# A change to a kernel

A Trainium2 kernel in raw Bass for eight cores. Each change is traced through the code before it is run; then its result is given, and at the end why.

## The inputs

From the reference program:

~~~python
kernel_name = 'mk_seq_postln_d1_jaxref_r4_db0c2b'
~~~

The reference program's inputs, by name, type and shape, before any split over the cores:

~~~text
L0_attn_hidden_states: float32 [2, 2048, 512]
L0_attn_Wq: float32 [512, 512]
L0_attn_bq: float32 [512]
L0_attn_Wk: float32 [256, 512]
L0_attn_bk: float32 [256]
L0_attn_Wv: float32 [256, 512]
L0_attn_bv: float32 [256]
L0_attn_Wo: float32 [512, 512]
L0_attn_bo: float32 [512]
L0_attn_rand_matrix: float32 [16, 32]
L0_ffn_gate_W_packed: int32 [4096, 256]
L0_ffn_gate_scales: float32 [4096, 16]
L0_ffn_up_W_packed: int32 [4096, 256]
L0_ffn_up_scales: float32 [4096, 16]
L0_ffn_down_W_packed: int32 [512, 2048]
L0_ffn_down_scales: float32 [512, 128]
~~~

## The kernel

This version passes the check below. Parts that the changes do not touch are left out, as marked.

~~~python
from contextlib import ExitStack
import concourse.bass as bass
from concourse import mybir
ALU = mybir.AluOpType
ACT = mybir.ActivationFunctionType
AX = mybir.AxisListType
F32 = mybir.dt.float32
F16 = mybir.dt.float16
I32 = mybir.dt.int32
U16 = mybir.dt.uint16
U8 = mybir.dt.uint8
F8 = mybir.dt.float8e5
P = 128
CORES = 8
HID = 512
# ... lines 16 to 18 left out
D = HID // HEADS
E = D // 2
# ... lines 21 to 24 left out
TB = TOKENS // CORES
QUARTERS = SEQ // TB
TT = TB // P
KT = HID // P
KVW = KV_HEADS * D
QKV = HID + 2 * KVW
HALF_HEADS = HEADS // 2
HALF_ROWS = TB // 2
QK_JOBS = (KVW + HID) // P
# ... lines 34 to 40 left out
UC = 512
# ... lines 42 to 44 left out
UW = 2 * UC
WBUF = UPC * 2 * UW
HALVES = ((0, 0), (0, 1), (1, 0))
W_SCALE = 256.0
# ... lines 49 to 51 left out
G_SCALE = X1_SCALE * FFN_SCALE
# ... lines 53 to 57 left out
ROUND = 1.5 * 2.0 ** 23
GELU_C = 0.7978845608028654
GELU_A = 0.044715
RSQRT_SEED = float(0x5F3759DF - (2 << 23) - (1 << 31))
WARM_UPS = 10
# ... lines 63 to 69 stand in the diff
C_SIGN = C_ONES4 + 2 * FIRST_HEADS - 4
C_BIAS = C_SIGN + 1
C_END = C_BIAS + QK_JOBS
S_SUM, S_MEAN, S_SQUARES, S_VAR, S_ROOT, S_STEP, S_DEV, S_VAR64, S_SHIFT, S_EPS, S_END = range(0, 44, 4)
BOTH = ((0, HALF_ROWS), (HALF_ROWS, TB))
HALF_TURNS_FROM = 0
TURNS = ([(0, nt, lo, hi) for lo, hi in BOTH for nt in range(NT)] +
# ... lines 77 to 80 left out
def downs_before(turn):
    return sum((hi - lo) // P for _, _, lo, hi in TURNS[:max(turn, 0)])
def last_turn(chunk, row=None):
    return max(t for t, (c, _, lo, hi) in enumerate(TURNS) if c == chunk and (row is None or lo <= row < hi))
def turn_that_held(turn):
    _, nt, lo, hi = TURNS[turn]
    return max((t for t in range(turn) if TURNS[t][1] == nt and TURNS[t][2] < hi and lo < TURNS[t][3]), default=-1)
def unit_of(chunk, kind, n):
    return chunk * UPC + UNIT_KINDS.index((kind, n))
def units_of_turn(turn):
    return UNIT_PLAN.get(turn, ())
class Own:
    def __init__(self, eng, sem):
        self.eng, self.sem, self.n = eng, sem, 0
    def tick(self, ins):
        ins.then_inc(self.sem, 1)
        self.n += 1
    def wait(self, but=0):
        self.eng.wait_ge(self.sem, self.n - but)
    def done(self, ins):
        self.tick(ins)
        self.wait()
def build(nc, xblk, x_rows, wqkv_d, wo_d, r_d, consts_d, bv_d, bo_d, table_d, codes_d, scales_d, out):
    with ExitStack() as ctx:
        def sb(name, cols, dt=F32):
            return ctx.enter_context(nc.sbuf_tensor(name, [P, cols], dt))
        def sem(name):
            return ctx.enter_context(nc.semaphore(name))
        def carve(t, off, cols, dt=F32):
            size = 2 if t.dtype == F16 else 4
            nbytes = cols * (2 if dt in (F16, U16) else 4)
            v = t[:, off // size:(off + nbytes) // size]
            return v if t.dtype == dt else v.bitcast(dt)
        WCOLS = QKV // 2
        PART = KT * WCOLS
        ZA = sb("zone_a", HALF_HEADS * KV_HEADS * TT * D)
        ZB = sb("zone_b", QK_JOBS * 3 * TB)
        ZC = sb("zone_c", 2 * 2 * PART, F16)
        ZD = sb("zone_d", 4 * HALF_HEADS * KV_HEADS * E)
        W0 = sb("weights_0", WBUF, F16)
        XT = sb("x_transposed", 2 * KT * TB, F16)
        WO = sb("wo_rows", KT * HID)
        XROWS = sb("rows", TT * HID)
        TAB = sb("rotary_table", 2 * TB)
        ANG = sb("angles", 512 + TT * KV_HEADS * E + HALF_HEADS * E)
        V = sb("values", TT * KVW)
        OT = sb("o_transposed", 2 * KT * P)
        CODES = sb("code_ring", 2 * UC, I32)
        SCL = sb("scale_ring", 2 * UC)
# ... lines 130 to 135 stand in the diff
                     ("turns", 2 * FIRST_HEADS * E))
        MISC = sb("misc", sum(n for _, n in misc_cols))
        part_of, at = {}, 0
        for name, n in misc_cols:
            part_of[name] = MISC[:, at:at + n]
# ... lines 141 to 149 left out
        wraw = carve(ZA, 0, 2 * PART).rearrange("p (c k n) -> p c k n", c=2, k=KT)
        xs = carve(ZA, 8 * PART, KT * TB).rearrange("p (k n) -> p k n", k=KT)
        ring32 = [carve(ZB, 8 * TB * k, 2 * TB) for k in range(QK_JOBS)]
        squares = carve(ZB, QK_JOBS * 8 * TB, QK_JOBS * TB).rearrange("p (s n) -> p s n", s=QK_JOBS)
        prod = [carve(z, 0, HALF_HEADS * KV_HEADS * TT * D).rearrange("p (h g t d) -> p h g t d", h=HALF_HEADS,
                                                                    g=KV_HEADS, t=TT) for z in (ZA, ZB)]
        weights = [W0[:, :], carve(ZA, 0, WBUF, F16), carve(ZB, 0, WBUF, F16)]
        wqkv = ZC[:, :].rearrange("p (c h k n) -> p c h k n", c=2, h=2, k=KT)
        zbuf = carve(ZC, 0, 2 * TB).rearrange("p (b n) -> p b n", b=2)
        gelu = carve(ZC, 8 * TB, 2 * TB).rearrange("p (b n) -> p b n", b=2)
        inter32 = carve(ZC, 16 * TB, 2 * TB).rearrange("p (b n) -> p b n", b=2)
        dif = ZD[:, :].rearrange("p (u n) -> p u n", u=4)
        inter = carve(ZD, 0, NT * 2 * TB, F16).rearrange("p (s h n) -> p s h n", s=NT, h=2)
        xt = XT[:, :].rearrange("p (h k n) -> p h k n", h=2, k=KT)
        wo = WO[:, :].rearrange("p (k n) -> p k n", k=KT)
        rows = XROWS[:, :].rearrange("p (t n) -> p t n", t=TT)
# ... lines 166 to 174 stand in the diff
            base = ((u % UPC) * 2 + half) * UW
            return weights[(u // UPC) % 3][:, base:base + UW]
        def hidden_weight(c, m, kt, half, nt):
            base = (kt % 2) * UC + (kt // 2 * 2 + m) * P
            return unit_weights(unit_of(c, "hidden", nt), half)[:, base:base + P]
        def down_weight(c, nt, half):
            return unit_weights(unit_of(c, "down", nt // 2), half)[:, (nt % 2) * UC:(nt % 2 + 1) * UC]
        def two(t, n, cols):
            return t[:, (n % 2) * cols:(n % 2 + 1) * cols]
        def by_nibble(v):
            return v.rearrange("p (n c) -> p n c", n=2)
        bank = [ctx.enter_context(nc.psum_tensor(f"bank{b}", [P, 512], F32))[:, :] for b in range(8)]
# ... lines 187 to 189 left out
        row_bank = bank[0:2] + bank[6:8]
        gate, up, down = bank[4:6], bank[2:4], row_bank
        x_loaded = [sem(f"x_loaded_{k}") for k in range(KT)]
        wraw_loaded = [[sem(f"wraw_loaded_{c}_{k}") for k in range(KT)] for c in range(2)]
        constants_loaded, table_loaded = sem("constants_loaded"), sem("table_loaded")
        biases_loaded = sem("out_biases_loaded")
        wo_loaded, rows_loaded, rows_biased = sem("wo_loaded"), sem("rows_loaded"), sem("rows_biased")
# ... lines 197 to 202 left out
        job_ready, rotated = sem("job_ready"), sem("rotated")
        value_ready, value_used = sem("value_ready"), sem("value_used")
# ... lines 205 to 207 left out
        feat_ready, feat_used = sem("feat_ready"), sem("feat_used")
        dif_ready, dif_ready_pool, dif_used = sem("dif_ready"), sem("dif_ready_pool"), sem("dif_used")
        pool_angles_ready = sem("pool_angles_ready")
        sin_ready, sin2_ready = sem("sin_ready"), sem("sin2_ready")
# ... lines 212 to 218 stand in the diff
        weight_hi, weight_lo = sem("weight_hi"), sem("weight_lo")
        gate_ready, up_ready = sem("gate_ready"), sem("up_ready")
        gate_squared, z_ready, tanh_ready = sem("gate_squared"), sem("z_ready"), sem("tanh_ready")
        inter_ready, inter_hi, inter_lo = sem("inter_ready"), sem("inter_hi"), sem("inter_lo")
        down_ready = sem("down_ready")
        mean_ready, spread_ready = sem("mean_ready"), sem("spread_ready")
# ... lines 225 to 231 stand in the diff
                eng.wait_ge(semaphore, value)
        def stat_of(base, of_rows):
            return stat[:, base + of_rows.start:base + of_rows.stop]
        def raw_score(u):
            if u in POOL_UNITS:
                return score[:, u, :]
            at = DVE_UNITS.index(u)
            return score_bank[:, at * PAIRS:(at + 1) * PAIRS]
        def product_operands(n):
# ... lines 241 to 243 left out
            heads = slice(quarter * (HALF_HEADS // 2), (quarter + 1) * (HALF_HEADS // 2))
# ... lines 245 to 248 left out
        def difference_operands(u, queries):
            shape = [P, HALF_HEADS, KV_HEADS, E]
            return (dif[:, u % 4, :].rearrange("p (h g e) -> p h g e", h=HALF_HEADS, g=KV_HEADS),
# ... lines 252 to 255 left out
        def products_by(pool, below):
            order = [n for step, n in (POOL_ORDER if pool else VECTOR_ORDER) if step == "product"]
            return max(i + 1 for i, n in enumerate(order) if n < below)
        @block.sync
        def _(sp):
# ... lines 261 to 268 left out
            def load_unit(u):
                ge(sp, c8_ready, u - 1)
                sp.dma_start(two(CODES, u, UC), codes_d[u]).then_inc(codes_loaded[u % 2], 16)
                ge(sp, w32_ready, u - 1)
                sp.dma_start(two(SCL, u, UC), scales_d[u]).then_inc(scales_loaded[u % 2], 16)
# ... lines 274 to 279 left out
            sp.dma_start(WO[:, :], wo_d).then_inc(wo_loaded, 16)
# ... lines 281 to 290 left out
        def _(pool):
            def x_low(k):
                pool.wait_ge(x_hi, k + 1)
                nc.gpsimd.tensor_tensor(xt[:, 1, k, :], xs[:, k, :], xt[:, 0, k, :], ALU.subtract).then_inc(x_lo, 1)
            def rows_bias(rt):
# ... lines 296 to 301 left out
            def product(n):
                rt, tt = divmod(n, TT)
                pool.wait_ge(score_ready, POOL_UNITS.index(rt // 2 * TT + tt) + 1)
                pool.wait_ge(value_used, tt // 2 + 1)
                to, scores, values = product_operands(n)
                nc.gpsimd.tensor_tensor(to, scores, values, ALU.mult).then_inc(prod_ready_pool, 1)
            def difference(u):
# ... lines 309 to 315 stand in the diff
        def _(act):
            def weights_high(c, k):
                act.wait_ge(wraw_loaded[c][k], 16)
                nc.scalar.activation(wqkv[:, c, 0, k, :], wraw[:, c, k, :], ACT.Copy, scale=W_SCALE).then_inc(wqkv_hi, 1)
            def square(k):
                act.wait_ge(job_ready, k + 1)
                nc.scalar.activation(squares[:, k, :], job[k], ACT.Square, bias=biases[:, k:k + 1]).then_inc(squared, 1)
            def root(half):
# ... lines 324 to 326 left out
            def sine(u):
# ... lines 328 to 330 left out
                    act.wait_ge(dif_ready, differences_by_vector(u + 1))
                nc.scalar.activation(dif[:, u % 4, :], dif[:, u % 4, :], ACT.Sin, scale=HALF_TURN).then_inc(sin_ready, 1)
                act.wait_ge(sin_ready, u + 1)
                nc.scalar.activation(dif[:, u % 4, :], dif[:, u % 4, :], ACT.Square).then_inc(sin2_ready, 1)
            def rescore(u):
# ... lines 336 to 345 stand in the diff
                                     ACT.Copy, scale=X1_SCALE).then_inc(x1_hi, 1)
            def narrow(u):
                act.wait_ge(codes_loaded[u % 2], 16 * (u // 2 + 1))
                ge(act, w32_ready, u - 1)
                nc.scalar.activation(two(C8, u, UC),
                                     two(CODES, u, UC).bitcast(U8).rearrange("p (n four) -> p n four", four=4)[:, :, 0],
                                     ACT.Copy).then_inc(c8_ready, 1)
            def weight_high(u):
                act.wait_ge(w32_ready, u + 1)
# ... lines 355 to 362 left out
                nc.scalar.activation(unit_weights(u, 0), two(W32, u, UW), ACT.Copy).then_inc(weight_hi, 1)
            def gate_square(t):
                _, _, lo, hi = TURNS[t]
                act.wait_ge(gate_ready, t + 1)
                ge(act, inter_ready, t - 1)
                nc.scalar.activation(zbuf[:, t % 2, lo:hi], gate[t % 2][:, lo:hi], ACT.Square,
                                     scale=GELU_A ** 0.5 / G_SCALE).then_inc(gate_squared, 1)
            def tanh(t):
                _, _, lo, hi = TURNS[t]
                act.wait_ge(z_ready, t + 1)
                nc.scalar.activation(zbuf[:, t % 2, lo:hi], zbuf[:, t % 2, lo:hi], ACT.Tanh,
                                     scale=GELU_C / G_SCALE).then_inc(tanh_ready, 1)
            def spread(n):
                norm, rt = divmod(n, TT)
                act.wait_ge(mean_ready, n + 1)
                nc.scalar.activation(row_bank[rt], rows[:, rt, :], ACT.Square, bias=stat[:, S_MEAN + rt:S_MEAN + rt + 1],
                                     accum_out=stat[:, S_SQUARES + rt:S_SQUARES + rt + 1]).then_inc(spread_ready, 1)
            def deviation(of_rows, norm):
                act.wait_ge(spread_ready, norm * TT + of_rows.stop)
                nc.scalar.activation(stat_of(S_DEV, of_rows), stat_of(S_SQUARES, of_rows), ACT.Sqrt,
                                     bias=stat[:, S_EPS:S_EPS + 1], scale=4.0 / HID).then_inc(deviation_ready, 1)
            def standardise_x1(rt):
                act.wait_ge(x1_shift_ready, 1)
                nc.scalar.activation(rows[:, rt, :], rows[:, rt, :], ACT.Identity, bias=stat[:, S_SHIFT + rt:S_SHIFT + rt + 1],
                                     scale=stat[:, S_ROOT + rt:S_ROOT + rt + 1]).then_inc(x1_ready, 1)
            def standardise(rt):
                act.wait_ge(shift_ready, rt // 2 + 1)
                nc.scalar.activation(rows[:, rt, :], rows[:, rt, :], ACT.Identity, bias=stat[:, S_SHIFT + rt:S_SHIFT + rt + 1],
                                     scale=stat[:, S_ROOT + rt:S_ROOT + rt + 1]).then_inc(out_shifted, 1)
            def inter_high(t):
                _, nt, lo, hi = TURNS[t]
                act.wait_ge(inter_ready, t + 1)
                ge(act, down_ready, downs_before(turn_that_held(t) + 1))
                nc.scalar.activation(inter[:, nt, 0, lo:hi], inter32[:, t % 2, lo:hi], ACT.Copy).then_inc(inter_hi, 1)
            for k in range(KT):
# ... lines 398 to 404 stand in the diff
                steps[step](n)
            for t in range(LAST):
                for step, n in SCALAR_EARLY.get(t, ()):
                    steps[step](n)
                units = units_of_turn(t)
                for u in units:
                    narrow(u)
# ... lines 412 to 415 left out
                for step, n in SCALAR_BETWEEN.get(t, ()):
                    steps[step](n)
# ... lines 418 to 427 left out
        def _(dve):
            own = Own(dve, own_sem)
            own_dq = Own(dve, own_dq_sem)
            def weights_low(c, k):
                dve.wait_ge(wqkv_hi, c * KT + k + 1)
                nc.vector.scalar_tensor_tensor(wqkv[:, c, 1, k, :], wraw[:, c, k, :], W_SCALE, wqkv[:, c, 0, k, :],
                                               ALU.mult, ALU.subtract).then_inc(wqkv_lo, 1)
            def prepare(_):
                dve.wait_ge(constants_loaded, 16 * 2)
                nc.vector.tensor_scalar(biases, cst[:, C_BIAS:C_END], W_SCALE, None, ALU.mult).then_inc(prepared, 1)
                nc.vector.tensor_scalar(rdir[:, 4 * E:], rdir[:, 4 * E:], cst[:, C_SIGN:C_SIGN + 1], None,
                                        ALU.mult).then_inc(prepared, 1)
                dve.wait_ge(prepared, 2)
            def rotate(k):
# ... lines 442 to 444 left out
                for c in range(2):
                    last = nc.vector.scalar_tensor_tensor(ring32[k][:, c * TB:(c + 1) * TB], job[k], biases[:, k:k + 1],
                                                          tab[:, c, :], ALU.add, ALU.mult)
                last.then_inc(rotated, 1)
            def value(pair):
                if pair == 0:
                    dve.wait_ge(biases_loaded, 16 * 2)
                dve.wait_ge(value_ready, pair + 1)
                nc.vector.scalar_tensor_tensor(
                    val[:, 2 * pair:2 * pair + 2, :], value_bank[pair].rearrange("p (t n) -> p t n", t=2), 1.0 / W_SCALE,
                    bv.unsqueeze(1).to_broadcast([P, 2, KVW]), ALU.mult, ALU.add).then_inc(value_used, 1)
            def norm_inverse(half):
                dve.wait_ge(norm_turned, half + 1)
                r = norms[half]
                own.done(nc.vector.tensor_scalar(
                    r, norm_bank[:, 0:TT * heads_of(half)].rearrange("p (t n) -> p t n", t=TT),
                    NORM_EPS * W_SCALE, TWO_PI, ALU.max, ALU.mult))
                nc.vector.reciprocal(r, r).then_inc(norm_used, 1)
            def normalise(n):
                half, tiles = (0, slice(2 * n, 2 * n + 2)) if n < 2 else (1, slice(0, TT))
# ... lines 465 to 469 left out
                own.done(nc.vector.tensor_tensor(
                    mine.rearrange("p (t h e) -> p t h e", t=count, e=E),
                    bank_.rearrange("p (t h e) -> p t h e", t=count, e=E),
                    norms[half][:, tiles, :].unsqueeze(3).to_broadcast([P, count, heads_of(half), E]), ALU.mult))
                own.done(nc.vector.tensor_scalar(turns, mine, ROUND, None, ALU.add))
                if half == 0:
                    by_tile = [v.rearrange("p (t n) -> p t n", t=count) for v in (turns, mine, bank_)]
                    keys, queries = slice(0, KV_HEADS * E), slice(KV_HEADS * E, FIRST_HEADS * E)
# ... lines 478 to 484 left out
                    if in_bank < count:
                        nc.vector.scalar_tensor_tensor(
                            pool_queries, by_tile[0][:, in_bank, queries], ROUND,
                            by_tile[1][:, in_bank, queries], ALU.subtract, ALU.subtract).then_inc(pool_angles_ready, 1)
                else:
                    own.tick(nc.vector.scalar_tensor_tensor(mine, turns, ROUND, mine, ALU.subtract, ALU.subtract))
                own.wait()
            def difference(u):
# ... lines 493 to 499 left out
                nc.vector.tensor_tensor(to, of_queries, of_keys, ALU.subtract).then_inc(dif_ready, 1)
            def scores(u):
# ... lines 502 to 506 left out
            def product(n):
# ... lines 508 to 510 left out
                to, scores, values = product_operands(n)
                nc.vector.scalar_tensor_tensor(to, scores, SCORE_SHIFT, values, ALU.add, ALU.mult).then_inc(prod_ready, 1)
            def mean(of_rows):
                nc.vector.tensor_scalar(stat_of(S_MEAN, of_rows), stat_of(S_SUM, of_rows), -1.0 / HID, None,
                                        ALU.mult).then_inc(mean_ready, len(of_rows))
            def add_to_rows(rt, psum, scale):
                own.tick(nc.vector.scalar_tensor_tensor(rows[:, rt, :], psum, scale, rows[:, rt, :], ALU.mult, ALU.add,
                                                        accum_out=stat[:, S_SUM + rt:S_SUM + rt + 1]))
            def add_attention(rt):
                dve.wait_ge(rows_biased, rt + 1)
                dve.wait_ge(att_ready, rt + 1)
                add_to_rows(rt, row_bank[rt], ATT_SCALE)
                own.wait()
                mean(range(rt, rt + 1))
            def newton_seed(of_rows, norm):
                squares_, y, t, v4 = [stat_of(base, of_rows) for base in (S_SQUARES, S_ROOT, S_STEP, S_VAR)]
                dve.wait_ge(spread_ready, norm * TT + of_rows.stop)
                own.done(nc.vector.tensor_scalar(v4, squares_, 4.0 / HID, 4.0 * LN_EPS, ALU.mult, ALU.add))
                own.tick(nc.vector.tensor_scalar(t.bitcast(I32), v4.bitcast(I32), 1, None, ALU.logical_shift_right))
                own.tick(nc.vector.tensor_scalar(stat_of(S_DEV, of_rows), squares_, 16.0 / HID, 16.0 * LN_EPS, ALU.mult, ALU.add))
                own.wait(but=1)
                own.tick(nc.vector.tensor_scalar(y.bitcast(I32), t.bitcast(I32), -1.0, RSQRT_SEED, ALU.mult, ALU.add))
                own.tick(nc.vector.tensor_scalar(stat_of(S_VAR64, of_rows), squares_, 64.0 / HID, 64.0 * LN_EPS, ALU.mult, ALU.add))
            def newton_step(of_rows, v):
                own.wait()
                for rt in of_rows:
                    y, t = stat[:, S_ROOT + rt:S_ROOT + rt + 1], stat[:, S_STEP + rt:S_STEP + rt + 1]
                    own.tick(nc.vector.tensor_scalar(t, y, y, stat[:, v + rt:v + rt + 1], ALU.mult, ALU.mult))
                for rt in of_rows:
                    y, t = stat[:, S_ROOT + rt:S_ROOT + rt + 1], stat[:, S_STEP + rt:S_STEP + rt + 1]
                    own.wait(but=len(of_rows) - 1)
                    own.tick(nc.vector.scalar_tensor_tensor(y, t, -3.0, y, ALU.add, ALU.mult))
# ... lines 543 to 546 left out
            def variance(of_rows, norm):
                dve.wait_ge(spread_ready, norm * TT + of_rows.stop)
                own.tick(nc.vector.tensor_scalar(stat_of(S_VAR, of_rows), stat_of(S_SQUARES, of_rows), -4.0 / HID, -4.0 * LN_EPS,
                                                 ALU.mult, ALU.add))
            def refined_root(of_rows, deviations):
                y, t, v4, dev = [stat_of(base, of_rows) for base in (S_ROOT, S_STEP, S_VAR, S_DEV)]
                dve.wait_ge(deviation_ready, deviations)
                own.done(nc.vector.reciprocal(y, dev))
                if len(of_rows) == 1:
                    own.done(nc.vector.tensor_scalar(t, y, y, v4, ALU.mult, ALU.mult))
                else:
                    own.done(nc.vector.tensor_tensor(t, y, y, ALU.mult))
                    own.done(nc.vector.tensor_tensor(t, t, v4, ALU.mult))
                own.done(nc.vector.scalar_tensor_tensor(y, t, 3.0, y, ALU.add, ALU.mult))
            def shift(of_rows):
                return nc.vector.tensor_tensor(stat_of(S_SHIFT, of_rows), stat_of(S_MEAN, of_rows), stat_of(S_ROOT, of_rows),
                                               ALU.mult)
            def standardise(rt):
                return nc.vector.tensor_scalar(rows[:, rt, :], rows[:, rt, :], stat[:, S_MEAN + rt:S_MEAN + rt + 1],
                                               stat[:, S_ROOT + rt:S_ROOT + rt + 1], ALU.add, ALU.mult)
            def first_norm(half):
# ... lines 568 to 571 left out
                else:
                    inverse_root(of_rows, 0)
                    own.wait()
                    for rt in of_rows:
                        standardise(rt).then_inc(x1_ready, 1)
            def add_ffn(of_rows):
                for rt in of_rows:
                    t = last_turn(CHUNKS - 1, rt * P)
                    dve.wait_ge(down_ready, downs_before(t) + rt - TURNS[t][2] // P + 1)
                    add_to_rows(rt, down[rt], 1.0 / (INTER_SCALE * FFN_SCALE))
                own.wait()
                mean(of_rows)
            def last_rows():
                add_ffn(range(2, 3))
                add_ffn(range(3, 4))
                variance(range(2, 3), 1)
                refined_root(range(2, 3), 2)
                shift(range(2, 3)).then_inc(shift_ready, 1)
# ... lines 590 to 601 stand in the diff
                bits, sign = two(BITS, u, UW).bitcast(U16), SIGN[:, :].bitcast(U16)
                low, high = slice(0, UC // 2), slice(UC // 2, UC)
                own_dq.tick(nc.vector.tensor_scalar(bits[:, low], pairs, 1, 0x0E0E,
                                                    ALU.logical_shift_left, ALU.bitwise_and))
                own_dq.tick(nc.vector.tensor_scalar(sign[:, low], pairs, 4, 0x8080,
                                                    ALU.logical_shift_left, ALU.bitwise_and))
                own_dq.tick(nc.vector.tensor_scalar(bits[:, high], pairs, 3, 0x0E0E,
                                                    ALU.logical_shift_right, ALU.bitwise_and))
                own_dq.tick(nc.vector.tensor_scalar(sign[:, high], pairs, 0, 0x8080,
                                                    ALU.logical_shift_right, ALU.bitwise_and))
# ... lines 612 to 618 stand in the diff
                    by_nibble(two(W32, u, UW)), by_nibble(two(BITS, u, UW).bitcast(F8)), FP4_BITS * FFN_SCALE,
                    two(SCL, u, UC).unsqueeze(1).to_broadcast([P, 2, UC]), ALU.mult, ALU.mult).then_inc(w32_ready, 1)
# ... lines 621 to 626 stand in the diff
                                        ALU.subtract).then_inc(weight_lo, 1)
            def inter_low(t):
                _, nt, lo, hi = TURNS[t]
                dve.wait_ge(inter_hi, t + 1)
                nc.vector.tensor_tensor(inter[:, nt, 1, lo:hi], inter32[:, t % 2, lo:hi], inter[:, nt, 0, lo:hi],
                                        ALU.subtract).then_inc(inter_lo, 1)
            nc.vector.memset(warm, 0.0).then_inc(zeroed, 1)
            own.done(nc.vector.memset(stat[:, S_EPS:S_EPS + 1], 4.0 * LN_EPS))
            steps = {"rotate": rotate, "value": value, "norm_inverse": norm_inverse, "norm": normalise, "scores": scores,
# ... lines 636 to 642 stand in the diff
                steps[step](n)
            for t in range(LAST):
                for step, n in VECTOR_EARLY.get(t, ()):
                    steps[step](n)
                _, _, lo, hi = TURNS[t]
# ... lines 648 to 650 left out
                nc.vector.scalar_tensor_tensor(zbuf[:, b, lo:hi], zbuf[:, b, lo:hi], 1.0, gate[b][:, lo:hi],
                                               ALU.add, ALU.mult).then_inc(z_ready, 1)
                for step, n in VECTOR_BETWEEN.get(t, ()):
                    steps[step](n)
                for u in units[:1]:
                    decode(u)
                for u in units_of_turn(t - 1)[-1:]:
                    weight_low(u)
                dve.wait_ge(tanh_ready, t + 1)
                own.done(nc.vector.scalar_tensor_tensor(gelu[:, b, lo:hi], zbuf[:, b, lo:hi], 1.0, gate[b][:, lo:hi],
                                                        ALU.add, ALU.mult))
                dve.wait_ge(up_ready, t + 1)
                ge(dve, inter_lo, t - 1)
                nc.vector.scalar_tensor_tensor(inter32[:, b, lo:hi], up[b][:, lo:hi], 0.5 * INTER_SCALE / G_SCALE ** 2,
                                               gelu[:, b, lo:hi], ALU.mult, ALU.mult).then_inc(inter_ready, 1)
                for step, n in VECTOR_LATE.get(t, ()):
                    steps[step](n)
# ... lines 668 to 670 left out
                for u in units[1:]:
                    decode(u)
                    weight_low(u - 1)
                    rescale(u)
            for step, n in VECTOR_EARLY[LAST]:
                steps[step](n)
        @block.tensor
        def _(pe):
            def warm_up(_):
                pe.wait_ge(zeroed, 1)
                for _ in range(WARM_UPS):
                    nc.tensor.matmul(bank[7], warm[:, 0:P], warm, start=True, stop=True)
            def project_heads(part):
                if part == 1:
                    pe.wait_ge(rotated, len(JOBS_OF[0]))
                for kt in range(KT):
                    pe.wait_ge(x_hi, kt + 1)
                    pe.wait_ge(wqkv_hi, part * KT + kt + 1)
                    if kt == KT - 1:
                        break
                    for a, b in ((0, 0), (1, 0), (0, 1)):
                        if a == 1:
                            pe.wait_ge(wqkv_lo, part * KT + kt + 1)
                        if b == 1:
                            pe.wait_ge(x_lo, kt + 1)
                        for k in JOBS_OF[part]:
                            col = (k - JOBS_OF[part].start) * P
                            nc.tensor.matmul(job[k], wqkv[:, part, a, kt, col:col + P], xt[:, b, kt, :],
                                             start=(kt == 0 and a + b == 0), stop=False)
                for k in JOBS_OF[part]:
                    col = (k - JOBS_OF[part].start) * P
                    for a, b in ((0, 0), (0, 1), (1, 0)):
# ... lines 703 to 706 left out
                        last = nc.tensor.matmul(job[k], wqkv[:, part, a, KT - 1, col:col + P], xt[:, b, KT - 1, :],
                                                start=False, stop=a == 1)
                    last.then_inc(job_ready, 1)
            def project_values(pair):
                if pair == 0:
                    pe.wait_ge(wqkv_lo, 2 * KT)
                for t in range(2):
                    tile = (2 * pair + t) * P
                    for kt in range(KT):
                        for a, b in HALVES:
                            last = nc.tensor.matmul(value_bank[pair][:, t * KVW:(t + 1) * KVW], xt[:, a, kt, tile:tile + P],
                                                    wqkv[:, 1, b, kt, WCOLS - KVW:],
                                                    start=(kt == 0 and a + b == 0), stop=(kt == KT - 1 and a == 1))
                last.then_inc(value_ready, 1)
            def sum_squares(half):
                if half == 1:
                    pe.wait_ge(norm_used, 1)
                for s in JOBS_OF[half]:
                    pe.wait_ge(squared, s + 1)
                    at = C_ONES4 + ONES_AT - 4 * (s - JOBS_OF[half].start)
                    last = nc.tensor.matmul(norm_bank[0:heads_of(half), :], cst[:, at:at + heads_of(half)],
                                            squares[:, s, :], start=s == JOBS_OF[half].start,
                                            stop=s == JOBS_OF[half].stop - 1)
                last.then_inc(norm_summed, 1)
            def turn_norms(half):
                pe.wait_ge(norm_ready, half + 1)
                count = heads_of(half)
                for tt in range(TT):
                    last = nc.tensor.transpose(norm_bank[:, tt * count:(tt + 1) * count],
                                               roots[0:count, tt * P:(tt + 1) * P], ident[0:count, 0:count])
                last.then_inc(norm_turned, 1)
            def directions(n):
# ... lines 739 to 745 left out
                for s in jobs:
                    pe.wait_ge(rotated, s + 1)
                    for tt in tiles:
                        at = (tt % per_bank) * width + (s - JOBS_OF[half].start) * 4 * E
                        for c in range(2):
                            last = nc.tensor.matmul(feat[half][tt // per_bank][:, at:at + 4 * E],
                                                    ring32[s][:, c * TB + tt * P:c * TB + (tt + 1) * P],
                                                    rdir[:, c * 4 * E:(c + 1) * 4 * E], start=c == 0, stop=c == 1)
                if half == 1 or part % 2:
                    last.then_inc(feat_ready, 1)
            def sum_heads(rt):
# ... lines 757 to 765 left out
                for h in range(KT):
                    for g in range(KV_HEADS):
                        last = nc.tensor.matmul(
                            row_bank[rt].rearrange("p (k h j) -> p k h j", k=KT, h=KT)[:, :, h, :],
                            prod[half][:, quarter * KT + h, g, :, :].rearrange("p t d -> p (t d)"), ident,
                            start=(g == 0), stop=(g == KV_HEADS - 1))
# ... lines 772 to 782 stand in the diff
                for kt in range(KT):
                    lo = (kt // 2) * 2 * P + kt % 2
                    last = nc.tensor.transpose(row_bank[rt][:, kt * P:(kt + 1) * P], rows[:, rt, lo:lo + 2 * P - 1:2], ident)
                last.then_inc(tr_ready, 1)
            def hidden(ps, m, t):
                c, nt, lo, hi = TURNS[t]
                for kt in range(KT):
                    for a, h in HALVES:
                        last = nc.tensor.matmul(ps[:, lo:hi], hidden_weight(c, m, kt, a, nt), xt[:, h, kt, lo:hi],
                                                start=(kt == 0 and a + h == 0), stop=(kt == KT - 1 and a == 1))
                return last
            def down_product(t):
# ... lines 795 to 797 left out
                for rt in range(lo // P, hi // P):
                    for a, h in HALVES:
                        last = nc.tensor.matmul(down[rt], inter[:, nt, a, rt * P:(rt + 1) * P], down_weight(c, nt, h),
                                                start=(c == 0 and nt == 0 and a + h == 0),
                                                stop=(c == CHUNKS - 1 and nt == NT - 1 and a == 1))
                    last.then_inc(down_ready, 1)
            steps = {"warm": warm_up, "heads": project_heads, "values": project_values, "norms": sum_squares, "turn_norms": turn_norms,
                     "directions": directions, "sum": sum_heads, "project_o": project_o, "turn_x1": turn_x1}
            for step, n in TENSOR_ORDER:
                steps[step](n)
            for t in range(LAST):
                for step, n in TENSOR_EARLY.get(t, ()):
                    steps[step](n)
# ... lines 811 to 821 left out
                for step, n in TENSOR_BETWEEN.get(t, ()):
                    steps[step](n)
                if t >= 2:
                    down_product(t - 2)
            down_product(LAST - 2)
            down_product(LAST - 1)
POOL_TILES = (0, 1)
# ... lines 829 to 840 stand in the diff
                 ("turned", 3), ("whi", 4), ("spread", 2)])
SCALAR_EARLY = {0: [("spread", 3)]}
SCALAR_BETWEEN = {2: [("keep_high", 2), ("keep_high", 3)], LAST - 2: [("spread", 4), ("spread", 5)]}
VECTOR_ORDER = ([("weights_low_0", k) for k in range(KT)] + [("prepare", 0), ("dq", 0)] +
                [("rotate", k) for k in range(4)] + [("weights_low_1", k) for k in range(KT)] +
                [("norm_inverse", 0), ("norm", 0), ("dif", 0), ("dif", 1), ("norm", 1), ("dif", 2), ("value", 0),
                 ("scores", 0), ("scores", 1), ("value", 1), ("scores", 2), ("product", 2),
# ... lines 848 to 854 stand in the diff
VECTOR_EARLY = {1: [("ln", 1)], 3: [("keep_low", 2), ("keep_low", 3)], LAST - 2: [("add_ffn", 0)], LAST - 1: [("seed", 0)],
                LAST: [("step", S_VAR), ("shift", 0), ("last_rows", 0)]}
VECTOR_BETWEEN = {LAST - 1: [("step", S_VAR64)]}
VECTOR_LATE = {LAST - 1: [("step", S_DEV)]}
# ... lines 859 to 870 left out
ROW_SHAPE = (BATCH, TT, HEADS // TT, QUARTERS, SEQ // HEADS // QUARTERS, HID)
# ... lines 872 to 887 left out
def kernel(**inputs):
# ... lines 889 to 891 left out
    a = {k.split("_", 1)[1]: np.asarray(val) for k, val in inputs.items()}
    x = a["attn_hidden_states"].reshape(TOKENS, HID)
# ... lines 894 to 896 left out
    rt = a["attn_rand_matrix"].T
# ... lines 898 to 901 left out
    x_rows = x.reshape(ROW_SHAPE).transpose(0, 3, 1, 2, 4, 5).reshape(CORES, TT, P, HID)
    wqkv = np.concatenate([a["attn_Wk"], a["attn_Wq"], a["attn_Wv"]])
    wqkv = wqkv.T.reshape(KT, P, 2, QKV // 2).transpose(2, 0, 1, 3)
    wo = a["attn_Wo"].T.reshape(KT, P, HID).transpose(1, 0, 2).reshape(P, KT * HID)
# ... lines 906 to 909 left out
    codes = np.empty((CHUNKS, UPC, P, UC), np.int32)
    scales = np.empty((CHUNKS, UPC, P, UC), np.float32)
    for c in range(CHUNKS):
        for u, (kind, n) in enumerate(UNIT_KINDS):
            if kind == "hidden":
                picked = c * CH + order[n * P:(n + 1) * P]
                both = [(a[f"ffn_{name}_W_packed"][picked], a[f"ffn_{name}_scales"][picked]) for name in ("gate", "up")]
                codes[c, u] = np.stack([w.reshape(P, 2, P) for w, _ in both], 2).transpose(3, 1, 2, 0).reshape(P, UC)
                scales[c, u] = np.stack([s[:, blocks_of] for _, s in both], 2).transpose(3, 1, 2, 0).reshape(P, UC)
# ... lines 919 to 921 left out
    codes = codes.reshape(ALL_UNITS, P, UC)
    scales = scales.reshape(ALL_UNITS, P, UC)
    shared = {"wqkv": wqkv, "wo": wo, "rdir": rdir.reshape(P, 8 * E), "consts": consts, "bv": a["attn_bv"],
# ... lines 925 to 938 left out
~~~

## The check

Each version is built for the chip and then run in the instruction-level simulator with its race detector on. The run must end, and the outputs must be finite and agree with the reference within bounds. A version can fail by a data race, a semaphore race, a deadlock, NaN or inf, wrong values, a read of memory that it has not written, or a refusal by the build. The simulator fills memory that was never written with NaN and refuses most reads of bytes that still belong to an earlier tile.

## Change 1, to the kernel above

~~~diff
--- before.py
+++ after.py
@@ -63,7 +63,8 @@
 PAIRS = HALF_HEADS * KV_HEADS
 SCORE_SCALE = -2.0 * GROUP / D
 SCORE_SHIFT = GROUP * E / D / SCORE_SCALE
-ATT_SCALE = SCORE_SCALE
+O_SCALE = 8.0
+ATT_SCALE = SCORE_SCALE / (O_SCALE * W_SCALE)
 C_IDENT = 0
 C_ONES4 = C_IDENT + P
 ONES_AT = FIRST_HEADS - 4
@@ -130,6 +131,7 @@
         C8 = sb("codes8", 2 * UC, U8)
         BITS = sb("fp4_bits", 2 * UW, U8)
         SIGN = sb("fp4_sign", UW, U8)
+        POOL_SIGN = sb("fp4_sign_pool", UW, U8)
         W32 = sb("weights32", 2 * UW)
         misc_cols = (("cst", C_END), ("rdir", 2 * 4 * E), ("bv", KVW), ("bo", HID), ("norms", TT * NORM_HEADS), ("roots", TB),
                      ("score", UNITS * HALF_HEADS * KV_HEADS), ("stat", S_END), ("biases", QK_JOBS), ("scratch", 1),
@@ -166,9 +168,11 @@
         tab = TAB[:, :].rearrange("p (c n) -> p c n", c=2)
         pool_queries = ANG[:, 512 + TT * KV_HEADS * E:]
         key_angles = ANG[:, 512:512 + TT * KV_HEADS * E].rearrange("p (t n) -> p t n", t=TT)
+        wo_halves = carve(ZC, 0, 2 * KT * HID, F16).rearrange("p (h k n) -> p h k n", h=2, k=KT)
+        ot = carve(ZC, 4 * KT * HID, 2 * 2 * KT * P, F16).rearrange("p (b h n) -> p b h n", b=2, h=2)
         warm = carve(V, 0, TB, F16)
         val = V[:, :].rearrange("p (t n) -> p t n", t=TT)
-        ot = OT[:, :].rearrange("p (b n) -> p b n", b=2)
+        ot32 = OT[:, :].rearrange("p (b n) -> p b n", b=2)
         def heads_of(half):
             return 4 * len(JOBS_OF[half])
         def unit_weights(u, half):
@@ -212,7 +216,8 @@
         score_ready = sem("score_ready")
         prod_ready, prod_ready_pool = sem("prod_ready"), sem("prod_ready_pool")
         sum_ready = sem("sum_ready")
-        ot_ready = sem("ot_ready")
+        ot_hi, ot_kept, ot_lo, ot_lo_pool = sem("ot_hi"), sem("ot_kept"), sem("ot_lo"), sem("ot_lo_pool")
+        wo_scaled, wo_hi, wo_lo = sem("wo_scaled"), sem("wo_hi"), sem("wo_lo")
         att_ready, x1_ready, tr_ready = sem("att_ready"), sem("x1_ready"), sem("tr_ready")
         x1_hi, x1_lo = sem("x1_hi"), sem("x1_lo")
         c8_ready, w32_ready = sem("c8_ready"), sem("w32_ready")
@@ -225,7 +230,8 @@
         deviation_ready, x1_shift_ready = sem("deviation_ready"), sem("x1_shift_ready")
         shift_ready, out_ready, out_shifted = sem("shift_ready"), sem("out_ready"), sem("out_shifted")
         out_written = sem("out_written")
-        own_sem, own_dq_sem = sem("vector_own"), sem("vector_own_dequant")
+        own_sem, own_dq_sem, pool_own_sem = sem("vector_own"), sem("vector_own_dequant"), sem("pool_own")
+        bits_ready = sem("bits_ready")
         block = ctx.enter_context(nc.Block())
         def ge(eng, semaphore, value):
             if value > 0:
@@ -309,7 +315,28 @@
                 pool.wait_ge(pool_angles_ready, 1)
                 to, of_queries, of_keys = difference_operands(u, pool_queries)
                 nc.gpsimd.tensor_tensor(to, of_queries, of_keys, ALU.subtract).then_inc(dif_ready_pool, 1)
-            steps = {"rows_bias": rows_bias, "product": product, "dif": difference}
+            def wo_low(_):
+                pool.wait_ge(wo_hi, 1)
+                nc.gpsimd.tensor_tensor(wo_halves[:, 1], wo, wo_halves[:, 0], ALU.subtract).then_inc(wo_lo, 1)
+            def turned_low(rt):
+                pool.wait_ge(ot_kept, rt - TT // 2 + 1)
+                nc.gpsimd.tensor_tensor(ot[:, rt % 2, 1, :], ot32[:, rt % 2, :], ot[:, rt % 2, 0, :],
+                                        ALU.subtract).then_inc(ot_lo_pool, 1)
+            own = Own(pool, pool_own_sem)
+            def decode(u):
+                pool.wait_ge(c8_ready, u + 1)
+                pool.wait_ge(w32_ready, u - 1)
+                pairs = two(C8, u, UC).bitcast(DECODE_TYPE)
+                bits, sign = two(BITS, u, UW).bitcast(DECODE_TYPE), POOL_SIGN[:, :].bitcast(DECODE_TYPE)
+                lanes = UC // DECODE_BYTES
+                low, high = slice(0, lanes), slice(lanes, 2 * lanes)
+                own.tick(nc.gpsimd.tensor_scalar(bits[:, low], pairs, 1, DECODE_BITS, ALU.logical_shift_left, ALU.bitwise_and))
+                own.tick(nc.gpsimd.tensor_scalar(sign[:, low], pairs, 4, DECODE_SIGN, ALU.logical_shift_left, ALU.bitwise_and))
+                own.tick(nc.gpsimd.tensor_scalar(bits[:, high], pairs, 3, DECODE_BITS, ALU.logical_shift_right, ALU.bitwise_and))
+                own.tick(nc.gpsimd.tensor_scalar(sign[:, high], pairs, 0, DECODE_SIGN, ALU.logical_shift_right, ALU.bitwise_and))
+                own.wait()
+                nc.gpsimd.tensor_tensor(bits, bits, sign, ALU.bitwise_or).then_inc(bits_ready, 1)
+            steps = {"decode": decode, "wo_low": wo_low, "turned_low": turned_low, "rows_bias": rows_bias, "product": product, "dif": difference}
             for step, n in POOL_ORDER:
                 steps[step](n)
         @block.scalar
@@ -336,10 +363,22 @@
                 act.wait_ge(dif_used, u + 1)
                 nc.scalar.activation(score[:, u, :], score[:, u, :], ACT.Copy,
                                      bias=SCORE_SHIFT).then_inc(score_ready, 1)
+            def wo_split(k):
+                if k == 0:
+                    act.wait_ge(wo_loaded, 16)
+                    act.wait_ge(value_ready, 2)
+                    act.wait_ge(job_ready, QK_JOBS)
+                nc.scalar.activation(wo[:, k, :], wo[:, k, :], ACT.Copy, scale=W_SCALE).then_inc(wo_scaled, 1)
+                act.wait_ge(wo_scaled, k + 1)
+                last = nc.scalar.activation(wo_halves[:, 0, k, :], wo[:, k, :], ACT.Copy)
+                if k == KT - 1:
+                    last.then_inc(wo_hi, 1)
             def turned(rt):
                 act.wait_ge(sum_ready, rt + 1)
                 ge(act, att_ready, rt - 1)
-                nc.scalar.activation(ot[:, rt % 2, :], row_bank[rt], ACT.Copy).then_inc(ot_ready, 1)
+                nc.scalar.activation(ot[:, rt % 2, 0, :], row_bank[rt], ACT.Copy, scale=O_SCALE).then_inc(ot_hi, 1)
+                if rt >= TT // 2:
+                    nc.scalar.activation(ot32[:, rt % 2, :], row_bank[rt], ACT.Copy, scale=O_SCALE).then_inc(ot_kept, 1)
             def keep_high(rt):
                 act.wait_ge(tr_ready, rt + 1)
                 nc.scalar.activation(xt[:, 0, :, rt * P:(rt + 1) * P], row_bank[rt].rearrange("p (k n) -> p k n", k=KT),
@@ -398,7 +437,7 @@
                 act.wait_ge(x_loaded[k], 16)
                 nc.scalar.activation(xt[:, 0, k, :], xs[:, k, :], ACT.Copy).then_inc(x_hi, 1)
                 weights_high(0, k)
-            steps = {"square": square, "root": root, "sine": sine, "rescore": rescore, "turned": turned,
+            steps = {"square": square, "root": root, "sine": sine, "rescore": rescore, "wo_split": wo_split, "turned": turned,
                      "keep_high": keep_high, "narrow": narrow, "whi": weight_high, "spread": spread, "deviation": lambda half: deviation(range(2 * half, 2 * half + 2), 0), "x1": standardise_x1,
                      "weights_high": lambda k: weights_high(1, k), "prepared": lambda _: act.wait_ge(prepared, 2)}
             for step, n in SCALAR_ORDER:
@@ -590,12 +629,18 @@
                 variance(range(3, 4), 1)
                 refined_root(range(3, 4), 3)
                 standardise(3).then_inc(out_ready, 1)
+            def turned_low(rt):
+                dve.wait_ge(ot_hi, rt + 1)
+                nc.vector.scalar_tensor_tensor(ot[:, rt % 2, 1, :], row_bank[rt], O_SCALE, ot[:, rt % 2, 0, :],
+                                               ALU.mult, ALU.subtract).then_inc(ot_lo, 1)
             def keep_low(rt):
                 dve.wait_ge(x1_hi, rt + 1)
                 nc.vector.scalar_tensor_tensor(
                     xt[:, 1, :, rt * P:(rt + 1) * P], row_bank[rt].rearrange("p (k n) -> p k n", k=KT), X1_SCALE,
                     xt[:, 0, :, rt * P:(rt + 1) * P], ALU.mult, ALU.subtract).then_inc(x1_lo, 1)
             def decode(u):
+                if u in POOL_DECODES:
+                    return
                 dve.wait_ge(c8_ready, u + 1)
                 ge(dve, w32_ready, u - 1)
                 pairs = two(C8, u, UC).bitcast(U16)
@@ -612,7 +657,10 @@
                 own_dq.wait()
                 own_dq.tick(nc.vector.tensor_tensor(bits, bits, sign, ALU.bitwise_or))
             def rescale(u):
-                own_dq.wait()
+                if u in POOL_DECODES:
+                    wait_for_bits(u)
+                else:
+                    own_dq.wait()
                 dve.wait_ge(scales_loaded[u % 2], 16 * (u // 2 + 1))
                 ge(dve, weight_lo, u - 1)
                 nc.vector.scalar_tensor_tensor(
@@ -621,6 +669,8 @@
             def dequantise(u):
                 decode(u)
                 rescale(u)
+            def wait_for_bits(u):
+                dve.wait_ge(bits_ready, POOL_DECODES.index(u) + 1)
             def weight_low(u):
                 dve.wait_ge(weight_hi, u + 1)
                 nc.vector.tensor_tensor(unit_weights(u, 1), two(W32, u, UW), unit_weights(u, 0),
@@ -636,7 +686,7 @@
                      "product": product, "prepare": prepare, "dif": difference,
                      "weights_low_0": lambda k: weights_low(0, k), "weights_low_1": lambda k: weights_low(1, k),
                      "add": add_attention, "variance": lambda half: variance(range(2 * half, 2 * half + 2), 0), "ln": first_norm,
-                     "keep_low": keep_low, "dq": dequantise, "wlo": weight_low, "add_ffn": lambda half: add_ffn(range(2 * half, 2 * half + 2)),
+                     "turned_low": turned_low, "keep_low": keep_low, "dq": dequantise, "wlo": weight_low, "add_ffn": lambda half: add_ffn(range(2 * half, 2 * half + 2)),
                      "seed": lambda _: newton_seed(range(0, 2), 1), "step": lambda v: newton_step(range(0, 2), v),
                      "shift": lambda _: (own.wait(), shift(range(0, 2)).then_inc(shift_ready, 1)), "last_rows": lambda _: last_rows()}
             for step, n in VECTOR_ORDER:
@@ -772,11 +822,17 @@
                 last.then_inc(sum_ready, 1)
             def project_o(rt):
                 if rt == 0:
-                    pe.wait_ge(wo_loaded, 16)
-                pe.wait_ge(ot_ready, rt + 1)
-                for kt in range(KT):
-                    last = nc.tensor.matmul(row_bank[rt], ot[:, rt % 2, kt * P:(kt + 1) * P], wo[:, kt, :],
-                                            start=kt == 0, stop=kt == KT - 1)
+                    pe.wait_ge(wo_lo, 1)
+                pe.wait_ge(ot_hi, rt + 1)
+                for a, h in HALVES:
+                    if a == 1:
+                        if rt < TT // 2:
+                            pe.wait_ge(ot_lo, rt + 1)
+                        else:
+                            pe.wait_ge(ot_lo_pool, rt - TT // 2 + 1)
+                    for kt in range(KT):
+                        last = nc.tensor.matmul(row_bank[rt], ot[:, rt % 2, a, kt * P:(kt + 1) * P], wo_halves[:, h, kt, :],
+                                                start=(kt == 0 and a + h == 0), stop=(kt == KT - 1 and a == 1))
                 last.then_inc(att_ready, 1)
             def turn_x1(rt):
                 pe.wait_ge(x1_ready, rt + 1)
@@ -829,12 +885,14 @@
 POOL_UNITS = tuple(u for u in range(UNITS) if u % TT in POOL_TILES)
 DVE_UNITS = tuple(u for u in range(UNITS) if u % TT not in POOL_TILES)
 POOL_DIFFERENCES = (3,)
+POOL_DECODES = (2, 3, 4, 5)
+DECODE_TYPE, DECODE_BYTES, DECODE_BITS, DECODE_SIGN = U16, 2, 0x0E0E, 0x8080
 POOL_ORDER = [("dif", 3), ("product", 0), ("product", 1), ("product", 4), ("product", 5), ("rows_bias", 0), ("rows_bias", 1),
-              ("rows_bias", 2), ("rows_bias", 3), ("product", 8), ("product", 9), ("product", 12), ("product", 13)]
+              ("rows_bias", 2), ("rows_bias", 3), ("wo_low", 0), ("product", 8), ("product", 9), ("product", 12), ("product", 13), ("turned_low", 2), ("turned_low", 3)]
 SCALAR_ORDER = ([("prepared", 0), ("narrow", 0), ("square", 0), ("square", 1), ("square", 2), ("square", 3),
                  ("root", 0)] + [("weights_high", k) for k in range(KT)] +
                 [("whi", 0), ("sine", 0), ("sine", 1), ("sine", 2), ("rescore", 0), ("sine", 3), ("rescore", 1),
-                 ("square", 4), ("square", 5), ("narrow", 1), ("root", 1), ("sine", 4),
+                 ("square", 4), ("square", 5), ("narrow", 1), ("root", 1)] + [("wo_split", k) for k in range(KT)] + [("sine", 4),
                  ("sine", 5), ("rescore", 4), ("turned", 0), ("sine", 6), ("rescore", 5), ("sine", 7),
                  ("turned", 1), ("narrow", 2), ("spread", 0), ("spread", 1), ("deviation", 0), ("x1", 0), ("x1", 1), ("whi", 1), ("turned", 2),
                  ("narrow", 3), ("whi", 2), ("keep_high", 0), ("keep_high", 1), ("narrow", 4), ("whi", 3),
@@ -848,7 +906,7 @@
                  ("rotate", 4), ("rotate", 5), ("scores", 3), ("product", 3),
                  ("product", 6), ("product", 7), ("norm_inverse", 1),
                  ("norm", 2), ("dif", 4), ("dif", 5), ("dif", 6), ("dif", 7), ("scores", 4), ("scores", 5),
-                 ("scores", 6), ("product", 10), ("scores", 7), ("product", 11), ("product", 14),
+                 ("turned_low", 0), ("scores", 6), ("product", 10), ("scores", 7), ("turned_low", 1), ("product", 11), ("product", 14),
                  ("product", 15), ("add", 0), ("add", 1), ("variance", 0), ("wlo", 0), ("ln", 0), ("dq", 1), ("dq", 2),
                  ("wlo", 1), ("keep_low", 0), ("keep_low", 1), ("dq", 3), ("wlo", 2), ("dq", 4), ("wlo", 3), ("add", 2),
                  ("wlo", 4), ("add", 3)])
~~~

### Trace

1. Hunks in diff order.
 - `O_SCALE = 8.0`; ATT_SCALE is divided by O_SCALE*W_SCALE.
 - POOL_SIGN: 2*512 = 1024 more bytes per partition.
 - `wo_halves` and `ot` are carved from ZC as fp16; OT becomes `ot32`.
 - Semaphores: `ot_ready` goes; ot_hi, ot_kept, ot_lo, ot_lo_pool, wo_scaled, wo_hi, wo_lo, pool_own and bits_ready come.
 - Pool gains wo_low, turned_low and decode.
 - Scalar gains wo_split; `turned` writes a high half and, for rt >= 2, a second fp32 copy.
 - Vector gains turned_low; decode/rescale branch on POOL_DECODES.
 - project_o runs three fp16 passes instead of one fp32 pass.
 - Order lists change; POOL_DECODES = (2, 3, 4, 5).

2. Sizes. QK_JOBS runs to 6 (`("square", 5)`), so KVW is 256, QKV 1024, WCOLS 512. TT is 4, TB 512, KT 4, PART 2048. ZC holds 4*2048 fp16 = 16384 bytes. `wo_halves` takes 2*4*512*2 = 8192 bytes at 0..8192. `ot` starts at 4*4*512 = 8192 and takes 2*2*512*2 = 4096, ending at 12288. Both fit and do not overlap. The full SBUF total cannot be formed from the printed lines; growth is 1 KiB.

3. Do the wo_halves writes hit wqkv while it is still read? ACT waits `value_ready, 2` and `job_ready, QK_JOBS`. All projections have then completed, and PE had waited for wqkv_lo up to 8, so the Vector writes are behind as well. The high halves of `ot` are written later on the same ACT queue, and its low halves by Vector and Pool behind `ot_hi` or `ot_kept`. Closed.

4. Can wo_split hang ACT? wo_split(0) follows root(1). value 1 on Vector precedes rotate 4 and 5, so PE's values(1) cannot depend on sine 4 or anything later. `wo_loaded` was needed by project_o(0) before add 0 and hence before dq 1; a load queue blocked ahead of it would already have stopped the passing version. Scaling in place is followed by `act.wait_ge(wo_scaled, k + 1)` before the read. wo_low waits wo_hi, incremented by the fourth copy; ScalarE is strict FIFO by the Trainium skill's PSUM page, and that wait covers the last scaling. No hang and no race here.

5. Values: row_bank times 8 is split, WO times 256 is split, and the three products scale by 2048. `ATT_SCALE = SCORE_SCALE / (O_SCALE * W_SCALE)` divides that out. The dropped low*low term is the pattern of HALVES. The numbers agree.

6. Do the later users of ZC (zbuf, gelu at 0..8192; inter32 at 8192..12288) collide with project_o's reads? Vector passes add 3 before its turn loop, which waits att_ready 4. On ACT, `SCALAR_EARLY = {0: [("spread", 3)]}` waits mean_ready 4, coming from add 3, and stands ahead of gate_square(0). Closed by that wait.

7. Who reads row_bank[rt] after sum_heads, and what holds PE off? ACT's `turned(rt)` reads it into ot high and increments ot_hi. Vector's turned_low(rt), for rt 0 and 1, waits only `ot_hi, rt + 1` and reads row_bank[rt]. For rt 2 and 3 ACT itself issues a second read of row_bank[rt] into ot32 after the instruction that increments ot_hi, and that read increments ot_kept. PE's project_o(rt) waits `ot_hi, rt + 1`, and the a == 0 passes then write `row_bank[rt]` with start=True. ot_lo or ot_lo_pool is waited only when a == 1, after eight matmuls into that bank.

8. Trip rt = 0: after ot_hi = 1, Vector reads bank 0 and PE may write bank 0. Could a PE wait between them order this? TENSOR_ORDER is left out. If sum(2) stood before project_o(0), it would need product 10 and 11, which follow turned_low 0 and 1 on Vector. So rt 0 and 1 stay undecided from the printed lines.

9. Trip rt = 2: bank 6. ACT issues the high copy (ot_hi becomes 3), then the ot32 copy reading bank 6. PE passes `ot_hi, 3` and writes bank 6 at once. ot_kept is waited only by Pool, and PE sees it only through ot_lo_pool, which comes after those matmuls. In SCALAR_ORDER, turned 2 is followed by narrow 3 and whi 2, so PE's earlier sums need nothing that lies after the ot32 copy. The write and the read are unordered. The copy can still be running when ot_hi fires; if the write then overlaps it on one bank and quadrant, that is what the Trainium skill's PSUM page calls a PSUM_COLLISION with wrong reads.

10. Is that reached? turned(2) waits sum_ready 3 and att_ready 1. Its predecessor whi 1 needs w32_ready 2, from dq 1, and unit 1 is not in POOL_DECODES. Products 8 to 11 come before dq on Vector. So turned(2) and project_o(2) are reached.

11. Who increments bits_ready? Only Pool's decode does. POOL_ORDER lists dif, product, rows_bias, wo_low, product, turned_low 2 and turned_low 3, with no ("decode", u), and the printed loop over POOL_ORDER is the only caller. No older left-out line could name that step, since Pool's table lacked it. Vector's dq 2 therefore returns from decode and stops for ever at `dve.wait_ge(bits_ready, 1)`. ACT then stops at whi 2, waiting w32_ready 3. A hang is certain if the run goes that far.

12. The Pool shift and bitwise instructions are never emitted, so their legality does not matter here.

13. Ranking. Two faults stand: the unordered write of row_bank[2] against ACT's second read, and the missing decode calls. Turned(2) precedes whi 2 on ACT and depends on nothing after dq 2, so a detector that reports at the access should meet the race before the machine runs dry. A check that looks for a stall first would name the hang instead. The forecast is a data race on the row banks, with the hang close behind.

Verdict before the run: it fails with a data race (chance of passing: 2 in 100).

### Result

The version failed with a data race.

~~~text
PsumBankConflict: PSUM bank conflict (core 0): PE WRITE(bank0) and the earlier DVE READ(bank0) both use PSUM bank 0, partitions 0-31, and nothing orders them: the earlier instruction is DVE instruction #66 and engine PE is only synchronized with DVE instructions through #64.
Prior Instruction I-1152 : DVE TensorScalarPtr wait:S[ot_hi]>=1 out=[dt.float16@zone_c_set+4608:[[8192, 128], [1, 512]]] in=[dt.float32@bank0_set:[[512, 128], [1, 512]], 8, dt.float16@zone_c_set+4096:[[8192, 128], [1, 512]]] op0=AluOpType.mult reverse0=False op1=AluOpType.subtract reverse1=False apply_transpose=False is_tensor_scalar_addr=False is_scalar_tensor_tensor=True is_tensor_tensor_scan=False negate_second_output=False  update:S[ot_lo]++1
Current Instruction I-2660 :  PE Matmult wait:S[ot_hi]>=1 out=[dt.float32@bank0_set:[[512, 128], [1, 512]]] in=[dt.float16@zone_c_set:[[8192, 128], [1, 512]], dt.float16@zone_c_set+4096:[[8192, 128], [1, 128]]] start_tensor_calc=True stop_tensor_calc=False tile_size=(128, 128) tile_position=(0, 0) 
~~~

## Trying a fix

Step 7's missing order, at the rt step 8 left undecided: PE's bank0 write waits `S[ot_hi]>=1`, while DVE #66 still reads bank0; PE knows DVE only through #64. The same slip at rt 2 and 3 needs `ot_kept`. Step 11's missing Pool decodes are supplied too.

~~~diff
--- before.py
+++ after.py
@@ -327,4 +327,5 @@
                 pool.wait_ge(c8_ready, u + 1)
                 pool.wait_ge(w32_ready, u - 1)
+                ge(pool, bits_ready, POOL_DECODES.index(u))
                 pairs = two(C8, u, UC).bitcast(DECODE_TYPE)
                 bits, sign = two(BITS, u, UW).bitcast(DECODE_TYPE), POOL_SIGN[:, :].bitcast(DECODE_TYPE)
@@ -825,10 +826,11 @@
                     pe.wait_ge(wo_lo, 1)
                 pe.wait_ge(ot_hi, rt + 1)
+                if rt < TT // 2:
+                    pe.wait_ge(ot_lo, rt + 1)
+                else:
+                    pe.wait_ge(ot_kept, rt - TT // 2 + 1)
                 for a, h in HALVES:
-                    if a == 1:
-                        if rt < TT // 2:
-                            pe.wait_ge(ot_lo, rt + 1)
-                        else:
-                            pe.wait_ge(ot_lo_pool, rt - TT // 2 + 1)
+                    if a == 1 and rt >= TT // 2:
+                        pe.wait_ge(ot_lo_pool, rt - TT // 2 + 1)
                     for kt in range(KT):
                         last = nc.tensor.matmul(row_bank[rt], ot[:, rt % 2, a, kt * P:(kt + 1) * P], wo_halves[:, h, kt, :],
@@ -889,5 +891,6 @@
 DECODE_TYPE, DECODE_BYTES, DECODE_BITS, DECODE_SIGN = U16, 2, 0x0E0E, 0x8080
 POOL_ORDER = [("dif", 3), ("product", 0), ("product", 1), ("product", 4), ("product", 5), ("rows_bias", 0), ("rows_bias", 1),
-              ("rows_bias", 2), ("rows_bias", 3), ("wo_low", 0), ("product", 8), ("product", 9), ("product", 12), ("product", 13), ("turned_low", 2), ("turned_low", 3)]
+              ("rows_bias", 2), ("rows_bias", 3), ("wo_low", 0), ("product", 8), ("product", 9), ("product", 12), ("product", 13),
+              ("decode", 2), ("turned_low", 2), ("decode", 3), ("decode", 4), ("turned_low", 3), ("decode", 5)]
 SCALAR_ORDER = ([("prepared", 0), ("narrow", 0), ("square", 0), ("square", 1), ("square", 2), ("square", 3),
                  ("root", 0)] + [("weights_high", k) for k in range(KT)] +
~~~

Every reader of `row_bank[rt]` now finishes before the first matmul into it. Pool's order follows ACT's: narrow 2, turned 2, narrow 3, narrow 4, turned 3, so no decode waits for a step behind it. The added `bits_ready` wait protects `POOL_SIGN` from the next decode. The main new risk is that 16-bit shifts and bitwise operations are now emitted on Pool, where the build may refuse them; left-out orders are a smaller one. Chance of passing: 55 in 100.

The patched version was refused by the build.

~~~text
AssertionError: tensor_scalar on nc.gpsimd: op0=logical_shift_left and op1=bitwise_and must each be one of bypass, add, subtract, mult, max, min, is_equal, is_gt, is_ge, is_le, is_lt, the Pool engine's TENSOR_SCALAR op set (neuron-cc: NCC_IXCG966 "Instruction engine check failed (Pool)"; a bit-vector op pair is a Vector-engine-only form there, NCC_IBIR766). not_equal and the bit-vector ops run on nc.vector.tensor_scalar; divide, pow, mod and abs_max on neither engine's tensor_scalar
  line 995, in kernel: build(nc, *args, out)
  line 296, in build: @block.gpsimd
  line 342, in _: steps[step](n)
  line 334, in decode: own.tick(nc.gpsimd.tensor_scalar(bits[:, low], pairs, 1, DECODE_BITS, ALU.logical_shift_left, ALU.bitwise_and))
~~~

### A second try, on top of the first

The build stopped before the simulator ran, so the first try's waits remain untested. Its scheduling of step 11's missing decodes emitted an illegal form that those missing calls had hidden. The message names `tensor_scalar` on `nc.gpsimd` with `logical_shift_left` and `bitwise_and`: Pool's set holds neither, and bit-vector operations run on Vector. All four `tensor_scalar` calls of Pool's decode pair a shift with `bitwise_and`, so another lane width would not help. The line at fault is `POOL_DECODES = (2, 3, 4, 5)`, which takes four units from Vector for an engine that cannot decode them. A repair has to give Vector those units and leave no decode step in `POOL_ORDER`. With an empty tuple, Vector's existing branch decodes every unit and waits `own_dq`, never `bits_ready`. The split fp16 output projection, Pool's `wo_low` and `turned_low`, and the row-bank waits stay.

~~~diff
--- before.py
+++ after.py
@@ -888,9 +888,9 @@
 DVE_UNITS = tuple(u for u in range(UNITS) if u % TT not in POOL_TILES)
 POOL_DIFFERENCES = (3,)
-POOL_DECODES = (2, 3, 4, 5)
+POOL_DECODES = ()
 DECODE_TYPE, DECODE_BYTES, DECODE_BITS, DECODE_SIGN = U16, 2, 0x0E0E, 0x8080
 POOL_ORDER = [("dif", 3), ("product", 0), ("product", 1), ("product", 4), ("product", 5), ("rows_bias", 0), ("rows_bias", 1),
               ("rows_bias", 2), ("rows_bias", 3), ("wo_low", 0), ("product", 8), ("product", 9), ("product", 12), ("product", 13),
-              ("decode", 2), ("turned_low", 2), ("decode", 3), ("decode", 4), ("turned_low", 3), ("decode", 5)]
+              ("turned_low", 2), ("turned_low", 3)]
 SCALAR_ORDER = ([("prepared", 0), ("narrow", 0), ("square", 0), ("square", 1), ("square", 2), ("square", 3),
                  ("root", 0)] + [("weights_high", k) for k in range(KT)] +
~~~

No refused instruction is emitted, and every unit takes the decode path of the passing kernel, with `bits_ready` waited by nobody. The projection's first matmul waits `ot_lo` or `ot_kept`, both incremented by steps that need nothing from that matmul. What remains is a fault that the first race hid, likely at a left-out user of a row bank or of `ZC`, or a value error in the split; the printed lines show neither. Chance of passing: 84 in 100.

The patched version passed the check.

The run confirms the row-bank waits and Vector's decode together; the row-bank waits were not simulated without that decode, and the patched version was not run on a chip. It cures the race. It gives up Pool's share of the decode and the overlap of a low-half or fp32 copy with the first eight matmuls. The `ot_hi` wait is now redundant. Pool's `decode`, with its added `bits_ready` wait, `POOL_SIGN` and `wait_for_bits` are left as dead code to remove.

## Why change 1 failed

One increment of `ot_hi` released a reader and the writer of a row bank together. Before the change ScalarE's single copy was the only reader of the head sums in the bank, and its `ot_ready` guarded the write.

The deciding rule is the Trainium skill's PSUM page: two engines on one bank and quadrant must be ordered. A chip would be harmed too: an overlap raises PSUM_COLLISION with wrong reads, and a late reader gets projection data instead of the head sums.

The rule behind the first try's refusal comes from the build: Pool's `tensor_scalar` takes no shift and no bitwise operation. While no order list called Pool's `decode`, nothing was emitted for the build to refuse, and Vector's `rescale(2)` was left to wait for a count that nothing raised. Before the change Vector decoded every unit and waited on its own semaphore.

The trace in hindsight. Step 7 decided it. Step 9 followed it to bank 6, while the detector met it first in bank 0, which step 8 left open because TENSOR_ORDER is not printed. The message settles that doubt for rt = 0; rt = 1 has the same code but was not reached. The bank 6 pair is likely, not run. In step 8, product 10 follows only `turned_low` 0 on Vector, while product 11 follows both; `sum(2)` needs product 11 too, so its point survives.

Step 10 is false in "Products 8 to 11 come before dq on Vector": Vector has 10 and 11, while 8 and 9 stand in POOL_ORDER; its conclusion survives.

Step 11's hang holds by the code but was not run. Step 12 held only while the calls were missing: scheduling them, as the first try did, brought the refusal. The patched version avoids both: its empty `POOL_DECODES` sends every unit through Vector's decode and `own_dq.wait()`, and its `POOL_ORDER` has no decode step.

To carry over. When a change adds a second reader of a PSUM bank that TensorE then overwrites, check that the first overwriting matmul is ordered after the completion of every reader, not just after the write of the operand it consumes. When a helper is never called, check that its engine accepts its instructions before adding the calls.
